# A change to a kernel

A Trainium2 kernel in Tile for eight cores. Each change is traced through the code before it is run; then its result is given, and at the end why.

## The inputs

From the reference program:

~~~python
kernel_name = 'mk_prb_d1_jaxref_r8_ab3474'
~~~

The reference program's inputs, by name, type and shape, before any split over the cores:

~~~text
L0_attn_x: bfloat16 [2, 512, 256]
L0_attn_Wq: bfloat16 [256, 256]
L0_attn_bq: bfloat16 [256]
L0_attn_Wk: bfloat16 [256, 256]
L0_attn_bk: bfloat16 [256]
L0_attn_Wv: bfloat16 [256, 256]
L0_attn_bv: bfloat16 [256]
L0_ffn_gate_w: bfloat16 [64, 256]
L0_ffn_w_gate_up: bfloat16 [64, 352, 256]
L0_ffn_w_down: bfloat16 [64, 256, 176]
L0_ffn_ws_gate_up: bfloat16 [704, 256]
L0_ffn_ws_down: bfloat16 [256, 352]
~~~

## The kernel

This version passes the check below.

~~~python
import numpy as np
import ml_dtypes
import concourse.bass as bass
import concourse.tile as tile
from concourse import mybir
from concourse.masks import make_identity
BF = mybir.dt.bfloat16
F32 = mybir.dt.float32
ACT = mybir.ActivationFunctionType
ALU = mybir.AluOpType
AX = mybir.AxisListType
RG = [list(range(8))]
ALL = ("core_a", "core_b", "hbm")
NT = 8
E = 8
SL = 32
F = 176
EPS_LN = 1e-5
EPS_TOPK = 1e-20
BIG = 256.0
def input_shard_spec():
    return {
        "L0_attn_Wq": (None, ALL),
        "L0_attn_Wk": (None, ALL),
        "L0_attn_Wv": (None, ALL),
        "L0_attn_bq": (ALL,),
        "L0_attn_bk": (ALL,),
        "L0_attn_bv": (ALL,),
        "L0_ffn_w_gate_up": (ALL, None, None),
        "L0_ffn_w_down": (ALL, None, None),
    }
def _bf(a):
    return np.ascontiguousarray(a, dtype=np.float32).astype(ml_dtypes.bfloat16)
CB_LT, CB_ON = 0, 128
def _const_bf():
    lt = (np.arange(128)[:, None] < np.arange(128)[None, :]).astype(np.float32)
    ones = np.full((128, 128), 1.0 / 256.0)
    return _bf(np.concatenate([lt, ones], axis=1))
def _const_iota():
    v = np.repeat(np.arange(SL) - BIG, 4 * E)
    return _bf(np.broadcast_to(v[None, :], (128, SL * 4 * E)))
def _const_head():
    betas = np.linspace(np.log2(1.0 / 32.0), np.log2(1.0 / 512.0), 8)
    g = 1.0 - np.exp2(betas)
    i = np.arange(128)
    out = np.zeros((8, 128, 132), np.float64)
    for h in range(8):
        d = (i[None, :] - i[:, None]).astype(np.float64)
        out[h, :, 0:128] = np.where(d >= 0, (g[h] ** -(i + 1.0))[:, None], 0.0)
        out[h, :, 128] = g[h] ** (i + 1.0)
        for r in range(3):
            out[h, :, 129 + r] = g[h] ** (127.0 - i + 128.0 * r)
    return out.reshape(8 * 128, 132).astype(np.float32)
def bc(ap, dims):
    return bass.AP(ap.tensor, ap.offset, [list(ap.ap[0])] + [list(d) for d in dims])
def kernel(tc: tile.TileContext, ins: dict, outs: list) -> None:
    nc = tc.nc
    x = ins["L0_attn_x"][:].flatten_outer_dims()
    out = outs[0][:].flatten_outer_dims()
    cb_d = nc.inline_tensor(_const_bf(), name="cbf")
    ci_d = nc.inline_tensor(_const_iota(), name="ciota")
    ch_d = nc.inline_tensor(_const_head(), name="chead")
    ET = mybir.EngineType
    with tc.sbuf_pool(name="sb", bufs=1) as sb, tc.psum_pool(name="ps", bufs=1) as ps:
        def mm(name, shape=(128, 512), dt=F32):
            return ps.tile(list(shape), dt, name=name, tag="mm", bufs=8)
        gw = sb.tile([64, 256], BF, name="gw")
        xt = [sb.tile([128, 4, 256], BF, name=f"xt{i}") for i in range(2)]
        xT = [sb.tile([128, 2, 512], BF, name=f"xT{i}") for i in range(2)]
        cb = sb.tile([128, 256], BF, name="cb")
        ci = sb.tile([128, SL, 4 * E], BF, name="ci")
        ch = sb.tile([128, 132], F32, name="ch")
        xo = sb.tile([128, 2, 128], BF, name="xo")
        wqkv = sb.tile([128, 2, 3, 32], BF, name="wqkv")
        bqkv = sb.tile([128, 3, 32], BF, name="bqkv")
        wgu = sb.tile([128, 2, E * 2 * F], BF, name="wgu")
        wdA = sb.tile([128, 1, E * 256], BF, name="wdA")
        wdB = sb.tile([128, 1, E * 256], BF, name="wdB")
        wsg = sb.tile([128, 2, 704], BF, name="wsg")
        wsd = sb.tile([128, 3, 256], BF, name="wsd")
        wgu_d = ins["L0_ffn_w_gate_up"][:].rearrange("e f h -> (e f) h")
        wd_d = ins["L0_ffn_w_down"][:].rearrange("e h f -> (e h) f")
        def load_wgu(p):
            nc.sync.dma_start_transpose(out=wgu[:, :, p * 704:(p + 1) * 704], in_=wgu_d[p * 704:(p + 1) * 704, :])
        order = tc.manual_schedule(engines={ET.PE, ET.Activation, ET.DVE, ET.Pool, ET.SP})
        order.__enter__()
        pid_dve = nc.vector.partition_id()
        pid_pe = nc.tensor.partition_id()
        fill = sb.tile([128, 512], BF, name="fill")
        negm = sb.tile([128, 1], BF, name="negm")
        eps_t = sb.tile([128, 1], F32, name="eps_t")
        nc.gpsimd.memset(fill[:], 0.0)
        def load_x(i, eng):
            eng.dma_start(out=xt[i][:], in_=x[512 * i:512 * i + 512, :].rearrange("(t p) h -> p t h", p=128))
        load_x(0, nc.sync)
        nc.scalar.dma_start(out=gw[:], in_=ins["L0_ffn_gate_w"][:])
        nc.scalar.preload_act_table_set("natural_log_exp_and_others")
        load_x(1, nc.sync)
        ident = sb.tile([128, 128], BF, name="ident")
        make_identity(nc, ident[:])
        nc.gpsimd.memset(negm[:], -1.0 / 256.0)
        nc.gpsimd.memset(eps_t[:], EPS_LN)
        pid_act = nc.scalar.partition_id()
        nc.scalar.dma_start(out=ch[:], in_=ch_d[bass.ds(pid_act * 128, 128), :])
        nc.gpsimd.dma_start(out=cb[:], in_=cb_d[:])
        nc.gpsimd.dma_start(out=ci[:], in_=ci_d[:].rearrange("p (s c) -> p s c", s=SL))
        for j, nm in enumerate(("Wq", "Wk", "Wv")):
            nc.gpsimd.dma_start(out=wqkv[:, :, j, :],
                                in_=ins["L0_attn_" + nm][:].rearrange("(k p) d -> p k d", p=128))
        load_wgu(0)
        nc.sync.dma_start_transpose(out=wdA[:], in_=wd_d[:, 0:128])
        nc.sync.dma_start_transpose(out=wdB[:], in_=wd_d[:, 48:176])
        for j, nm in enumerate(("bq", "bk", "bv")):
            nc.sync.dma_start(out=bqkv[:, j, :], in_=ins["L0_attn_" + nm][:].partition_broadcast(128))
        for p in range(1, 4):
            load_wgu(p)
        nc.sync.dma_start_transpose(out=wsg[:], in_=ins["L0_ffn_ws_gate_up"][:])
        for c, f0 in enumerate((0, 128, 224)):
            nc.sync.dma_start_transpose(out=wsd[:, c:c + 1, :], in_=ins["L0_ffn_ws_down"][:, f0:f0 + 128])
        lt = cb[:, CB_LT:CB_LT + 128]
        ones = cb[:, CB_ON:CB_ON + 128]
        Sbd = sb.tile([128, 2, 4, 32], BF, name="Sbd")
        nc.gpsimd.memset(Sbd[:], 0.0)
        pid_pool = nc.gpsimd.partition_id()
        mnp = [mm(f"mnp{i}", (128, 4)) for i in range(2)]
        mn = sb.tile([128, NT], F32, name="mn")
        def dummy(*n):
            w = mm("warm")
            for c in n:
                nc.tensor.matmul(w[:, 0:c], lhsT=fill[:, 0:128], rhs=fill[:, 0:c], start=True, stop=True)
        def means(i):
            for t in range(4):
                for k in range(2):
                    nc.tensor.matmul(mnp[i][:, t:t + 1], lhsT=xT[i][:, k, 128 * t:128 * t + 128], rhs=negm[:],
                                     start=(k == 0), stop=(k == 1))
        gj = sb.tile([64, 256], BF, name="gj")
        gmv = sb.tile([64, 1], F32, name="gmv")
        ghl = sb.tile([64, 2, 256], BF, name="ghl")
        sh = sb.tile([128, NT], F32, name="sh")
        def shift(i):
            nc.vector.tensor_scalar(sh[:, 4 * i:4 * i + 4], xt[i][:, :, 0], -0.0625, None, op0=ALU.mult)
        shift(0)
        nc.vector.tensor_scalar(gj[:], gw[:], 1.0 / 256.0, None, op0=ALU.mult, op1=ALU.add, accum_out=gmv[:])
        nc.vector.tensor_scalar(ghl[:, 0, :], gw[:], gmv[:, 0:1], None, op0=ALU.subtract)
        nc.vector.scalar_tensor_tensor(ghl[:, 1, :], in0=gw[:], scalar=gmv[:, 0:1], in1=ghl[:, 0, :],
                                       op0=ALU.subtract, op1=ALU.subtract)
        def turn(i):
            for k in range(2):
                for t in range(4):
                    nc.tensor.transpose(xtp[i][k][:, t, :], xt_(4 * i + t)[:, 128 * k:128 * k + 128], ident[:])
        def xt_(t):
            return xt[t // 4][:, t % 4, :]
        xtp = [[mm(f"xtp{i}{k}", (128, 4, 128), BF) for k in range(2)] for i in range(2)]
        gtp = mm("gtp", (128, 2, 2, 64), BF)
        dummy(512, 512, 256)
        turn(0)
        for q in range(2):
            for k in range(2):
                nc.tensor.transpose(gtp[:, q, k, :], ghl[:, q, 128 * k:128 * k + 128], ident[0:64, 0:64])
        turn(1)
        gT = sb.tile([128, 2, 2, 64], BF, name="gT")
        s2 = sb.tile([128, NT], F32, name="s2")
        dm = sb.tile([128, NT], F32, name="dm")
        var = sb.tile([128, NT], F32, name="var")
        rstd = sb.tile([128, NT], F32, name="rstd")
        nmr = sb.tile([128, NT], F32, name="nmr")
        lv = sb.tile([128, NT], F32, name="lv")
        junk = sb.tile([128, 256], BF, name="junk")
        def square(t):
            nc.scalar.activation(junk[:], xt_(t), ACT.Square, bias=sh[:, t:t + 1], scale=0.0625,
                                 accum_out=s2[:, t:t + 1])
        def var_of(i):
            c = slice(4 * i, 4 * i + 4)
            nc.gpsimd.tensor_scalar(dm[:, c], sh[:, c], 16.0, 0.0, op0=ALU.mult, op1=ALU.add)
            nc.gpsimd.tensor_tensor(dm[:, c], dm[:, c], mn[:, c], op=ALU.subtract)
            nc.gpsimd.tensor_tensor(dm[:, c], dm[:, c], dm[:, c], op=ALU.mult)
        def var_end(i):
            c = slice(4 * i, 4 * i + 4)
            nc.gpsimd.tensor_tensor(var[:, c], s2[:, c], dm[:, c], op=ALU.subtract)
        def rstd_of(i):
            c = slice(4 * i, 4 * i + 4)
            nc.scalar.activation(lv[:, c], var[:, c], ACT.Ln, bias=eps_t[:])
            nc.scalar.activation(rstd[:, c], lv[:, c], ACT.Exp, scale=-0.5)
        lg = [mm(f"lg{i}", (128, 4, 64)) for i in range(2)]
        def logits(i):
            for t in range(4):
                for q in range(4):
                    nc.tensor.matmul(lg[i][:, t, :], lhsT=xT[i][:, q % 2, t * 128:(t + 1) * 128],
                                     rhs=gT[:, q // 2, q % 2, :], start=(q == 0), stop=(q == 3))
        dve, act = nc.vector.tensor_copy, nc.scalar.copy
        def turned(i):
            for k in range(2):
                dve(xT[i][:, k, :], xtp[i][k][:].rearrange("p t c -> p (t c)"))
        def take_means(i):
            act(mn[:, 4 * i:4 * i + 4], mnp[i][:])
        for t in range(4):
            square(t)
        turned(0)
        shift(1)
        dve(gT[:], gtp[:])
        turned(1)
        means(0)
        logits(0)
        means(1)
        logits(1)
        square(4)
        take_means(0)
        var_of(0)
        var_end(0)
        square(5)
        take_means(1)
        var_of(1)
        square(6)
        rstd_of(0)
        square(7)
        t8 = sb.tile([128, NT, 8], F32, name="t8")
        mask = sb.tile([128, NT, E], BF, name="mask")
        posm = sb.tile([128, NT * E], BF, name="posm")
        P = sb.tile([128, SL, NT, E], BF, name="P")
        xn = sb.tile([128, NT, 256], BF, name="xn")
        qp = [mm(f"qp{b}", (128, 4, 3, 32)) for b in range(2)]
        posp = [mm(f"posp{i}", (128, 32)) for i in range(2)]
        def top(i):
            for t in range(4):
                nc.vector.max(out=t8[:, 4 * i + t, :], in_=lg[i][:, t, :])
            nc.vector.tensor_tensor(mask[:, 4 * i:4 * i + 4, :], lg[i][:, :, bass.ds(pid_dve * 8, 8)],
                                    bc(t8[:, 4 * i, 5:6], [[8, 4], [0, E]]), op=ALU.is_ge)
        def half(i):
            return mask[:, 4 * i:4 * i + 4, :].rearrange("p t e -> p (t e)")
        def slot_mm(i):
            nc.tensor.matmul(posp[i][:], lhsT=lt, rhs=half(i), start=True, stop=True)
        def slot(i):
            nc.vector.scalar_tensor_tensor(posm[:, 32 * i:32 * i + 32], in0=half(i), scalar=-BIG, in1=posp[i][:],
                                           op0=ALU.mult, op1=ALU.add)
        def onehot(i):
            nc.vector.tensor_tensor(P[:, :, 4 * i:4 * i + 4, :].rearrange("p s t e -> p s (t e)"),
                                    ci[:], bc(posm[:, 32 * i:32 * i + 1], [[0, SL], [1, 32]]),
                                    op=ALU.is_equal)
        def qkv_mm(b):
            for n in range(4):
                for k in range(2):
                    nc.tensor.matmul(qp[b][:, n].rearrange("p j d -> p (j d)"),
                                     lhsT=xT[b][:, k, n * 128:(n + 1) * 128], rhs=wc[:, k, :],
                                     start=(k == 0), stop=(k == 1))
        def norm(t, eng):
            if eng is nc.scalar:
                eng.activation(xn[:, t, :], xt_(t), ACT.Identity, bias=nmr[:, t:t + 1], scale=rstd[:, t:t + 1])
            else:
                eng.tensor_scalar(xn[:, t, :], xt_(t), mn[:, t:t + 1], rstd[:, t:t + 1], op0=ALU.add, op1=ALU.mult)
        top(0)
        slot_mm(0)
        slot(0)
        onehot(0)
        arg = sb.tile([128, NT, 70], F32, name="arg")
        ex = sb.tile([128, NT, 70], F32, name="ex")
        xg = sb.tile([128, 2, E, NT, SL], BF, name="xg")
        def gather(t, engs):
            gp = mm(f"gp{t}", (128, 2, E, SL))
            for k in range(2):
                nc.tensor.matmul(gp[:, k], lhsT=xn[:, t, k * 128:(k + 1) * 128],
                                 rhs=P[:, :, t, :].rearrange("p s e -> p e s"), start=True, stop=True)
            if len(engs) == 1:
                engs[0](xg[:, :, :, t, :], gp[:])
            else:
                for k in range(2):
                    engs[k](xg[:, k, :, t, :], gp[:, k])
        top(1)
        for t in (0, 1):
            norm(t, nc.gpsimd)
        dummy(512, 512, 512)
        gather(0, (act,))
        var_end(1)
        rstd_of(1)
        gather(1, (act,))
        slot_mm(1)
        for t in (2, 3):
            norm(t, nc.gpsimd)
        slot(1)
        onehot(1)
        wpm = sb.tile([128, 96], F32, name="wpm")
        wc = sb.tile([128, 2, 96], BF, name="wc")
        wp_ = mm("wmean", (128, 96))
        for k in range(2):
            nc.tensor.matmul(wp_[:], lhsT=ones, rhs=wqkv[:, k].rearrange("p j d -> p (j d)"),
                             start=(k == 0), stop=(k == 1))
        gather(2, (act,))
        nc.scalar.copy(wpm[:], wp_[:])
        gather(3, (act,))
        for t in (5, 7):
            norm(t, nc.gpsimd)
        for t in (4, 6):
            norm(t, nc.vector)
        nc.gpsimd.tensor_tensor(wc[:], wqkv[:].rearrange("p k j d -> p k (j d)"), bc(wpm[:], [[0, 2], [1, 96]]),
                                op=ALU.subtract)
        for t in (4, 5, 6, 7):
            gather(t, (dve,) if t in (4, 6) else (act,))
        nc.gpsimd.tensor_tensor(arg[:, :, 64:70], t8[:, :, 0:6], bc(t8[:, :, 0:1], [[8, NT], [0, 6]]),
                                op=ALU.subtract)
        nc.gpsimd.tensor_tensor(arg[:, :, 64:70], arg[:, :, 64:70], bc(rstd[:], [[1, NT], [0, 6]]), op=ALU.mult)
        for i in range(2):
            nc.vector.tensor_tensor(arg[:, 4 * i:4 * i + 4, 0:64], lg[i][:],
                                    bc(t8[:, 4 * i, 0:1], [[8, 4], [0, 64]]), op=ALU.subtract)
        nc.gpsimd.tensor_tensor(arg[:, :, 0:64], arg[:, :, 0:64], bc(rstd[:], [[1, NT], [0, 64]]), op=ALU.mult)
        nc.scalar.activation(ex[:], arg[:], ACT.Exp)
        nc.scalar.preload_act_table_set("silu_and_others")
        for hf in range(2):
            nc.scalar.dma_start(out=xo[:, hf, :],
                                in_=x[bass.ds((pid_act // 2) * 128 + 512 * hf, 128), bass.ds((pid_act % 2) * 128, 128)])
        wdAv = wdA[:, 0, :].rearrange("p (e h) -> p e h", e=E)
        wdBv = wdB[:, 0, :].rearrange("p (e h) -> p e h", e=E)
        hs = {}
        spare = []
        def bank(name, shape, dt=F32):
            if not spare:
                return mm(name, shape, dt)
            b = spare.pop(0)
            spare.append(b)
            ap = b[:].bitcast(dt)[:, 0:int(np.prod(shape[1:]))]
            names = "abcd"[:len(shape) - 1]
            return ap.rearrange(f"p ({' '.join(names)}) -> p {' '.join(names)}",
                                **{c: d for c, d in zip(names, shape[1:])})
        def gate_up(p, src, n, tag):
            for part in range(3):
                gu = bank(f"gu{tag}{p}{part}", (128, 2, 256))
                n_ = 112 if part == 1 else 128
                for half in range(2):
                    for k in range(2):
                        st_, sp_ = k == 0, k == 1
                        fo = half * F
                        if part < 2:
                            e = 2 * p + part
                            c0 = e * 352 + fo + (48 if part == 0 else 0)
                            nc.tensor.matmul(gu[0:n_, half, 0:n], lhsT=wgu[:, k, c0:c0 + n_], rhs=src(k, e),
                                             start=st_, stop=sp_)
                        else:
                            for q in range(2):
                                e = 2 * p + q
                                c0 = e * 352 + fo + (0 if q == 0 else 112)
                                nc.tensor.matmul(gu[64 * q:64 * q + 64, half, 0:n], lhsT=wgu[:, k, c0:c0 + 64],
                                                 rhs=src(k, e), start=st_, stop=sp_)
                hs[tag, p, part] = glu(gu[0:n_, 0, 0:n], gu[0:n_, 1, 0:n], n_, n, f"{tag}{p}{part}", tag[0])
        def glu(g, u, n_, n, nm, ring="m"):
            sg = sb.tile([128, 256], BF, name=f"sg{nm}", tag="sg" + ring, bufs=12)
            hh = sb.tile([128, 256], BF, name=f"hh{nm}", tag="hh" + ring, bufs=15)
            nc.scalar.activation(sg[0:n_, 0:n], g, ACT.Silu)
            nc.vector.tensor_tensor(hh[0:n_, 0:n], sg[0:n_, 0:n], u, op=ALU.mult)
            return hh
        def down(p, dst, n, tag, engs):
            yp = [bank(f"yp{tag}{2 * p + q}", (128, 2, 256)) for q in range(2)]
            halves = [(h, slice(h * 128, h * 128 + 128)) for h in range(n // 128)]
            for h, cs in halves:
                for q in range(2):
                    r = slice(64 * q, 64 * q + 64)
                    nc.tensor.matmul(yp[q][:, h, :], lhsT=hs[tag, p, 2][r, cs],
                                     rhs=(wdAv, wdBv)[q][r, 2 * p + q, :], start=(h == 0), stop=False,
                                     skip_group_check=True)
            for q in range(2):
                kk = 128 if q == 0 else 112
                for h, cs in halves:
                    nc.tensor.matmul(yp[q][:, h, :], lhsT=hs[tag, p, q][0:kk, cs],
                                     rhs=(wdBv, wdAv)[q][0:kk, 2 * p + q, :], start=False, stop=(h == n // 128 - 1),
                                     skip_group_check=True)
                engs[q](dst(2 * p + q), yp[q][:, 0:n // 128, :] if n > 128 else yp[q][:, 0, :])
        y = sb.tile([128, E, 2, 256], BF, name="y")
        def main_src(k, e):
            return xg[:, k, e].rearrange("p t s -> p (t s)")
        def main_dst(e):
            return y[:, e]
        xno = sb.tile([128, 2, 256], BF, name="xno")
        xoT = sb.tile([128, 2, 2, 128], BF, name="xoT")
        hsh = []
        def shared_t():
            xp = mm("xp", (128, 2, 2, 128), BF)
            for hf in range(2):
                for k in range(2):
                    nc.tensor.transpose(xp[:, k, hf, :], xno[:, hf, 128 * k:128 * k + 128], ident[:])
            nc.scalar.copy(xoT[:], xp[:])
        def shared_gate_up_mm(c):
            f0 = (0, 128, 224)[c]
            gu = mm(f"sgu{c}", (128, 2, 256))
            for half in range(2):
                for k in range(2):
                    c0 = 352 * half + f0
                    nc.tensor.matmul(gu[:, half, :], lhsT=wsg[:, k, c0:c0 + 128],
                                     rhs=xoT[:, k].rearrange("p a t -> p (a t)"), start=(k == 0), stop=(k == 1))
            return gu
        def shared_glu(c, gu):
            hsh.append(glu(gu[:, 0, :], gu[:, 1, :], 128, 256, f"s{c}"))
        qkv = sb.tile([128, 3, NT, 32], BF, name="qkv")
        qs = sb.tile([128, NT, 32], BF, name="qs")
        ksc = sb.tile([128, 3, NT, 32], BF, name="ksc")
        kqT = sb.tile([128, 4, 128], BF, name="kqT")
        sm = sb.tile([128, 2, 4, 128], BF, name="sm")
        ao = sb.tile([128, 8, 2, 32], BF, name="ao")
        def attn_qkv(b):
            for n in range(4):
                nc.vector.scalar_tensor_tensor(qkv[:, :, 4 * b + n, :], in0=qp[b][:, n],
                                               scalar=rstd[:, 4 * b + n:4 * b + n + 1], in1=bqkv[:],
                                               op0=ALU.mult, op1=ALU.add)
        def attn_prep():
            nc.gpsimd.tensor_scalar(qs[:], qkv[:, 0], ch[:, 128:129], 0.0, op0=ALU.mult, op1=ALU.add)
            for r_ in range(3):
                nc.gpsimd.tensor_scalar(ksc[:, r_], qkv[:, 1], ch[:, 129 + r_:130 + r_], 0.0,
                                        op0=ALU.mult, op1=ALU.add)
        def attn_transposes():
            tp = mm("tp", (128, 4, 128), BF)
            for b in range(2):
                nc.tensor.transpose(tp[:, b, :], qkv[:, 1, 4 * b:4 * b + 4, :].rearrange("p n d -> p (n d)"), ident[:])
            for b in range(2):
                nc.tensor.transpose(tp[:, 2 + b, :], qs[:, 4 * b:4 * b + 4, :].rearrange("p n d -> p (n d)"), ident[:])
            nc.scalar.copy(kqT[:], tp[:])
            Sp = mm("Sp", (128, 2, 32))
            for b in range(2):
                for n in range(1, 4):
                    for m in range(n):
                        nc.tensor.matmul(Sp[32 * n:32 * n + 32, b, :], lhsT=ksc[:, n - 1 - m, 4 * b + m, :],
                                         rhs=qkv[:, 2, 4 * b + m, :], start=(m == 0), stop=(m == n - 1))
            for n in range(1, 4):
                r = slice(32 * n, 32 * n + 32)
                nc.scalar.copy(Sbd[r, :, n, :], Sp[r, :, :])
        def attn_scores():
            scp = [mm(f"scp{n}", (128, 2, 128)) for n in range(4)]
            for b in range(2):
                for n in range(4):
                    r = slice(32 * n, 32 * n + 32)
                    nc.tensor.matmul(scp[n][:, b, :], lhsT=kqT[r, b, :], rhs=kqT[r, 2 + b, :], start=True, stop=True)
            for n in range(4):
                nc.vector.tensor_tensor(sm[:, :, n, :], scp[n][:], bc(ch[:, 0:128], [[0, 2], [1, 128]]), op=ALU.mult)
        def attn_out():
            ap = mm("ap", (128, 2, 4, 32))
            for b in range(2):
                nc.tensor.matmul(ap[:, b], lhsT=kqT[:, 2 + b, :], rhs=Sbd[:, b], start=(b == 0), stop=False,
                                 skip_group_check=True)
            for b in range(2):
                for n in range(4):
                    nc.tensor.matmul(ap[:, b, n, :], lhsT=sm[:, b, n, :], rhs=qkv[:, 2, 4 * b + n, :],
                                     start=False, stop=(b == 1 and n == 3), skip_group_check=True)
            for c in range(2):
                nc.scalar.copy(bc(ao[:, c, 0, 0:1], [[128, 4], [32, 2], [1, 32]]),
                               ap[:].rearrange("p b n d -> p n b d"))
        zs = sb.tile([128, NT], F32, name="zs")
        e6 = sb.tile([128, NT], F32, name="e6")
        rden = sb.tile([128, NT], F32, name="rden")
        cw = sb.tile([128, NT, E], F32, name="cw")
        comb = sb.tile([128, NT, E], BF, name="comb")
        Pw = sb.tile([128, 2, E, 4, SL], BF, name="Pw")
        S = sb.tile([128, 2, E, 128], BF, name="S")
        def combine():
            nc.vector.reduce_sum(zs[:], ex[:, :, 0:64], axis=AX.X)
            nc.vector.reduce_sum(e6[:], ex[:, :, 64:70], axis=AX.X)
            nc.vector.scalar_tensor_tensor(rden[:], in0=zs[:], scalar=EPS_TOPK, in1=e6[:], op0=ALU.mult, op1=ALU.add)
            nc.vector.reciprocal(rden[:], rden[:])
            nc.vector.reduce_max(mxf[:], cnt[:], axis=AX.X)
            nc.vector.tensor_scalar(mxi[:], mxf[:], 256.0, None, op0=ALU.mult)
            attn_prep()
            nc.gpsimd.tensor_tensor(cw[:], ex[:, :, bass.ds(pid_pool * 8, 8)], mask[:], op=ALU.mult)
            nc.gpsimd.tensor_tensor(comb[:], cw[:], bc(rden[:], [[1, NT], [0, E]]), op=ALU.mult)
        def own_rows():
            for hf in range(2):
                nc.gpsimd.tensor_copy(xno[:, hf, :],
                                      xn[:, bass.ds(pid_pool // 2 + 4 * hf, 1), :].rearrange("p o h -> p (o h)"))
        def weigh(hf, eng):
            eng.tensor_tensor(Pw[:, hf], P[:, :, 4 * hf:4 * hf + 4, :].rearrange("p s t e -> p e t s"),
                              bc(comb[:, 4 * hf, 0:1], [[1, E], [E, 4], [0, SL]]), op=ALU.mult)
            nc.sync.dma_start_transpose(out=S[:, hf], in_=Pw[:, hf].rearrange("p e t s -> p (e t s)"))
        def zero_rows():
            for e in range(0, E, 2):
                nc.gpsimd.memset(wdBv[0:16, e, :], 0.0)
        mxf = sb.tile([128, 1], F32, name="mxf")
        mxi = sb.tile([128, 1], mybir.dt.int32, name="mxi")
        cnt = mm("cnt", (128, 64))
        qkv_mm(0)
        qkv_mm(1)
        nc.tensor.matmul(cnt[:], lhsT=ones, rhs=mask[:].rearrange("p t e -> p (t e)"), start=True, stop=True)
        zero_rows()
        attn_qkv(0)
        attn_qkv(1)
        combine()
        gate_up(0, main_src, 256, "m")
        weigh(1, nc.gpsimd)
        gate_up(1, main_src, 256, "m")
        weigh(0, nc.vector)
        own_rows()
        nc.gpsimd.memset(wsd[0:32, 2, :], 0.0)
        gate_up(2, main_src, 256, "m")
        down(0, main_dst, 256, "m", (act, act))
        attn_transposes()
        gate_up(3, main_src, 256, "m")
        down(1, main_dst, 256, "m", (act, dve))
        attn_scores()
        shared_t()
        down(2, main_dst, 256, "m", (act, dve))
        attn_out()
        shared_glu(0, shared_gate_up_mm(0))
        down(3, main_dst, 256, "m", (dve, act))
        pb = sb.tile([128, NT, 256], BF, name="pb")
        def scatter(hf):
            op = [mm(f"op{hf}{g}", (128, 256)) for g in range(4)]
            for e in range(E):
                for g in range(4):
                    r = slice(32 * g, 32 * g + 32)
                    nc.tensor.matmul(op[g][:], lhsT=S[r, hf, e, :], rhs=y[r, e, hf, :],
                                     start=(e == 0), stop=(e == E - 1))
            return op
        def evacuate(hf, op):
            for g in range(4):
                (act if g % 2 else dve)(pb[:, 4 * hf + g, :], op[g][:])
        posf = sb.tile([128, 4 * E], F32, name="posf")
        P2 = sb.tile([128, SL, 4, E], BF, name="P2")
        Pw2 = sb.tile([128, E, 4, SL], BF, name="Pw2")
        S2 = sb.tile([128, E, 128], BF, name="S2")
        xg2 = sb.tile([128, 2, E, 4, SL], BF, name="xg2")
        y2 = sb.tile([128, E, 256], BF, name="y2")
        def extra_round(hf, n):
            nc.vector.tensor_scalar(posf[:], posm[:, 32 * hf:32 * hf + 32], float(-SL * n), None, op0=ALU.add)
            nc.vector.tensor_tensor(P2[:].rearrange("p s t e -> p s (t e)"), ci[:],
                                    bc(posf[:, 0:1], [[0, SL], [1, 32]]), op=ALU.is_equal)
            for t in range(4):
                gp = bank(f"gx{hf}{n}{t}", (128, 2, E, SL))
                for k in range(2):
                    nc.tensor.matmul(gp[:, k], lhsT=xn[:, 4 * hf + t, k * 128:(k + 1) * 128],
                                     rhs=P2[:, :, t, :].rearrange("p s e -> p e s"), start=True, stop=True)
                act(xg2[:, :, :, t, :], gp)
            nc.vector.tensor_tensor(Pw2[:], P2[:].rearrange("p s t e -> p e t s"),
                                    bc(comb[:, 4 * hf, 0:1], [[1, E], [E, 4], [0, SL]]), op=ALU.mult)
            for q in range(2):
                sp = bank(f"sx{hf}{n}{q}", (128, 4, 128), BF)
                for e in range(4):
                    nc.tensor.transpose(sp[:, e, :], Pw2[:, 4 * q + e].rearrange("p t s -> p (t s)"), ident[:])
                dve(S2[:, 4 * q:4 * q + 4, :], sp)
            for p in range(4):
                tag = f"x{hf}{n}"
                gate_up(p, lambda k, e: xg2[:, k, e].rearrange("p t s -> p (t s)"), 128, tag)
                down(p, lambda e: y2[:, e, :], 128, tag, (act, dve))
            for g in range(4):
                r = slice(32 * g, 32 * g + 32)
                ox = bank(f"ox{hf}{n}{g}", (128, 256))
                for e in range(E):
                    nc.tensor.matmul(ox, lhsT=S2[r, e, :], rhs=y2[r, e, :], start=(e == 0), stop=(e == E - 1))
                nc.vector.tensor_tensor(pb[:, 4 * hf + g, :], pb[:, 4 * hf + g, :], ox, op=ALU.add)
        def extra(hf):
            with tc.If(mx > SL):
                for n in range(1, 128 // SL):
                    extra_round(hf, n)
        ra = sb.tile([128, 8, 2, 32], BF, name="ra")
        rp = [sb.tile([128, 8, 128], BF, name=f"rp{hf}") for hf in range(2)]
        fo_ = [sb.tile([128, 128], BF, name=f"fo{hf}") for hf in range(2)]
        fa = [sb.tile([128, 8, 128], BF, name=f"fa{hf}") for hf in range(2)]
        def fin_a(hf):
            fin = mm(f"fin{hf}", (128, 128))
            nc.tensor.matmul(fin[:], lhsT=ident[:], rhs=xo[:, hf, :], start=True, stop=False)
            nc.tensor.matmul(fin[:], lhsT=ident[:], rhs=ra[:, bass.ds((pid_pe % 2) * 4, 4), hf, :], start=False, stop=False)
            return fin
        def fin_b(hf):
            for r in range(8):
                nc.tensor.matmul(fin[hf][:], lhsT=ident[:], rhs=rp[hf][:, r, :], start=False, stop=(hf == 1 and r == 7))
        def fin_c(hf):
            for c in range(3):
                nc.tensor.matmul(fin[hf][:], lhsT=hsh[c][:, 128 * hf:128 * hf + 128],
                                 rhs=wsd[:, c, bass.ds((pid_pe % 2) * 128, 128)], start=False, stop=(hf == 0 and c == 2))
        with tc.collective(replica_groups=RG, shared_outs=[ra[:], rp[0][:], rp[1][:], fa[0][:], fa[1][:]],
                           sems=5) as cc:
            s1, s2, s3, s4, s5 = cc.sems
            i1 = cc.remote_dma_broadcast_einops(ra[:].rearrange("p r a d -> p r (a d)"),
                                                ao[:].rearrange("p r a d -> p r (a d)"), remote_sem=s1,
                                                rearrange="R p S f -> S p R f")
            op = scatter(0)
            evacuate(0, op)
            op = scatter(1)
            spare += [mm(f"spare{i}") for i in range(2)]
            sgu = [shared_gate_up_mm(c) for c in (1, 2)]
            mx = nc.values_load(mxi[0:1, 0:1], engines=[ET.PE, ET.Activation, ET.DVE], min_val=0, max_val=128)
            i2 = []
            for hf in range(2):
                if hf == 1:
                    evacuate(1, op)
                extra(hf)
                i2.append(cc.remote_dma_broadcast_einops(
                    rp[hf][:], pb[:, 4 * hf:4 * hf + 4, :].rearrange("p t (q f) -> p (t q) f", q=2),
                    remote_sem=(s2, s3)[hf], rearrange="R p S f -> S p R f"))
            for c in (1, 2):
                shared_glu(c, sgu[c - 1])
            cc.wait_inc(s1, i1, acquire=[ra[:]])
            fin = [fin_a(hf) for hf in range(2)]
            i3 = []
            for hf in range(2):
                cc.wait_inc((s2, s3)[hf], i2[hf], acquire=[rp[hf][:]])
                fin_b(hf)
                if hf == 0:
                    fin_c(0)
                    fin_c(1)
                nc.vector.tensor_copy(fo_[hf][:], fin[hf][:])
                i3.append(cc.remote_dma_broadcast_einops(fa[hf][:], fo_[hf][:], remote_sem=(s4, s5)[hf],
                                                         repeat="R p f -> S p R f"))
            for hf in range(2):
                cc.wait_inc((s4, s5)[hf], i3[hf], acquire=[fa[hf][:]])
                nc.sync.dma_start(out=out[512 * hf:512 * hf + 512, :].rearrange("(t p) f -> p t f", p=128),
                                  in_=fa[hf][:].rearrange("p (t q) f -> p t (q f)", q=2))
        order.__exit__(None, None, None)
~~~

## The check

Each version is built for the chip and then run in the instruction-level simulator with its race detector on. The run must end, and the outputs must be finite and agree with the reference within bounds. A version can fail by a data race, a semaphore race, a deadlock, NaN or inf, wrong values, a read of memory that it has not written, or a refusal by the build. The simulator fills memory that was never written with NaN and refuses most reads of bytes that still belong to an earlier tile. Tile gives a tile its slot at its first write; tiles of one tag take their slots in the order in which the code first writes them, while other ready work may be reordered; a deadlock over slots is found when the kernel is built.

## Change 1, to the kernel above

~~~diff
--- before.py
+++ after.py
@@ -121,6 +121,9 @@
         ones = cb[:, CB_ON:CB_ON + 128]
         Sbd = sb.tile([128, 2, 4, 32], BF, name="Sbd")
         nc.gpsimd.memset(Sbd[:], 0.0)
+        thr = sb.tile([128, 128 // SL - 1], F32, name="thr")
+        for r in range(1, 128 // SL):
+            nc.gpsimd.memset(thr[:, r - 1:r], SL * r / 256.0)
         pid_pool = nc.gpsimd.partition_id()
         mnp = [mm(f"mnp{i}", (128, 4)) for i in range(2)]
         mn = sb.tile([128, NT], F32, name="mn")
@@ -451,7 +454,8 @@
             nc.vector.scalar_tensor_tensor(rden[:], in0=zs[:], scalar=EPS_TOPK, in1=e6[:], op0=ALU.mult, op1=ALU.add)
             nc.vector.reciprocal(rden[:], rden[:])
             nc.vector.reduce_max(mxf[:], cnt[:], axis=AX.X)
-            nc.vector.tensor_scalar(mxi[:], mxf[:], 256.0, None, op0=ALU.mult)
+            nc.vector.tensor_scalar(nxc[:], thr[:], mxf[:, 0:1], None, op0=ALU.is_lt, op1=ALU.add, accum_out=nxf[:])
+            nc.vector.tensor_copy(nxi[:], nxf[:])
             attn_prep()
             nc.gpsimd.tensor_tensor(cw[:], ex[:, :, bass.ds(pid_pool * 8, 8)], mask[:], op=ALU.mult)
             nc.gpsimd.tensor_tensor(comb[:], cw[:], bc(rden[:], [[1, NT], [0, E]]), op=ALU.mult)
@@ -467,7 +471,9 @@
             for e in range(0, E, 2):
                 nc.gpsimd.memset(wdBv[0:16, e, :], 0.0)
         mxf = sb.tile([128, 1], F32, name="mxf")
-        mxi = sb.tile([128, 1], mybir.dt.int32, name="mxi")
+        nxc = sb.tile([128, 128 // SL - 1], F32, name="nxc")
+        nxf = sb.tile([128, 1], F32, name="nxf")
+        nxi = sb.tile([128, 1], mybir.dt.int32, name="nxi")
         cnt = mm("cnt", (128, 64))
         qkv_mm(0)
         qkv_mm(1)
@@ -512,7 +518,7 @@
         xg2 = sb.tile([128, 2, E, 4, SL], BF, name="xg2")
         y2 = sb.tile([128, E, 256], BF, name="y2")
         def extra_round(hf, n):
-            nc.vector.tensor_scalar(posf[:], posm[:, 32 * hf:32 * hf + 32], float(-SL * n), None, op0=ALU.add)
+            nc.vector.tensor_scalar(posf[:], posf[:], float(-SL), None, op0=ALU.add)
             nc.vector.tensor_tensor(P2[:].rearrange("p s t e -> p s (t e)"), ci[:],
                                     bc(posf[:, 0:1], [[0, SL], [1, 32]]), op=ALU.is_equal)
             for t in range(4):
@@ -539,9 +545,9 @@
                     nc.tensor.matmul(ox, lhsT=S2[r, e, :], rhs=y2[r, e, :], start=(e == 0), stop=(e == E - 1))
                 nc.vector.tensor_tensor(pb[:, 4 * hf + g, :], pb[:, 4 * hf + g, :], ox, op=ALU.add)
         def extra(hf):
-            with tc.If(mx > SL):
-                for n in range(1, 128 // SL):
-                    extra_round(hf, n)
+            nc.vector.tensor_copy(posf[:], posm[:, 32 * hf:32 * hf + 32])
+            with tc.For_i(0, nx):
+                extra_round(hf, 1)
         ra = sb.tile([128, 8, 2, 32], BF, name="ra")
         rp = [sb.tile([128, 8, 128], BF, name=f"rp{hf}") for hf in range(2)]
         fo_ = [sb.tile([128, 128], BF, name=f"fo{hf}") for hf in range(2)]
@@ -569,7 +575,7 @@
             op = scatter(1)
             spare += [mm(f"spare{i}") for i in range(2)]
             sgu = [shared_gate_up_mm(c) for c in (1, 2)]
-            mx = nc.values_load(mxi[0:1, 0:1], engines=[ET.PE, ET.Activation, ET.DVE], min_val=0, max_val=128)
+            nx = nc.values_load(nxi[0:1, 0:1], min_val=0, max_val=128 // SL - 1)
             i2 = []
             for hf in range(2):
                 if hf == 1:
~~~

### Trace

1. Hunks, in order.
 - New fp32 tile `thr`, [128, 3], filled by three Pool memsets.
 - `combine` drops `mxi` and computes `nxc`, `nxf` and `nxi` on DVE.
 - The tile declarations follow: `nxc` [128, 3], `nxf` [128, 1], and `nxi` [128, 1] int32.
 - `extra_round` steps `posf` in place by -32.
 - `extra` seeds `posf` from `posm`, then runs `tc.For_i(0, nx)` around one traced round in place of an `If` around three.
 - `values_load` reads `nxi`, names no engines, and is bounded 0..3.

2. Thresholds. `SL * r / 256.0` for r = 1, 2, 3 gives 0.125, 0.25 and 0.375, in columns 0, 1 and 2. `range(1, 128 // SL)` covers exactly the three columns of `thr`, so no column keeps NaN. The memsets write SBUF from Pool, which is legal.

3. Is `mxf` in the same unit? `ones` holds 1/256 and `mask` holds 0 or 1, so `cnt` is count/256, exact in fp32, and equal on every partition. A count of 32 gives 0.125; 0.125 < 0.125 is false, so nx = 0. A count of 33 gives one true compare, so nx = 1. A count of 64 gives 1, 65 gives 2, 97 gives 3 and 128 gives 3. That is the number of 32-slot rounds beyond the first, and the bound of 3 holds.

4. Is the new compare legal? The operand `mxf[:, 0:1]` is a per-partition fp32 scalar in SBUF and the data is fp32 in SBUF. The form with `None`, `op1=ALU.add` and `accum_out` is the one that produces `gmv`, where it sums over the free dimension; here it sums 0/1 values into an fp32 `nxf`. No low-precision accumulation arises.

5. Does DVE read `mxf` too early? The Trainium skill's Vector engine page says that a statistic used as the next instruction's scalar is read stale without a semaphore. These are tile accesses with a read-after-write dependency, and Tile emits the wait for such an edge. The same applies to `nxf` into `tensor_copy(nxi[:], nxf[:])`, which turns 0..3 into int32 exactly. `thr` comes from Pool far earlier and is also tracked.

6. Names. `combine` is defined above `nxc`, `nxf` and `nxi`, but it is called after those assignments, so the closure finds them. `mxi` has no remaining reader; its single use became `nxi`. `mx` was read only in `extra`, which now reads `nx`, bound before the first call of `extra(hf)`.

7. Slot arithmetic. `posm` holds pos - 256 for a selected token and pos otherwise, with integers of magnitude up to 256, exact in bf16. The copy to fp32 `posf` is exact.
 - Trip 0: `posf` = posm - 32, the old n = 1.
 - Trip 1: posm - 64, the old n = 2.
 - Trip 2: posm - 96, the old n = 3.
 A selected token at pos 70 gives -186, -218 and -250. `ci` covers -256..-225, so only trip 1's start value must match: -250 lies inside that range and -218 does not.

8. That last remark needs correction. Starting from 70 - 256 = -186, trip 0 gives -218, trip 1 gives -250 and trip 2 gives -282. Trip 1 matches s = 6, which is 70 - 64. An unselected token has pos - 96 ≥ -96, which never matches. The decrement stands before `P2` is built, so trip 0 does not repeat the first 32 slots.

9. Does hf = 1 inherit the old `posf`? `nc.vector.tensor_copy(posf[:], posm[:, 32 * hf:32 * hf + 32])` stands outside the loop and runs for each hf. With nx = 0 `posf` is merely written and `pb` stays as evacuated, which is correct since every count is at most 32.

10. Loop-carried buffers. `posf` and `pb` are meant to carry. `P2`, `Pw2`, `S2`, `xg2` and `y2` are wholly rewritten each trip before being read. The `hh` tiles of parts 0 and 1 have 112 or 128 rows, and `down` reads `[0:kk]` with matching 128 or 112. For q = 1, n_ = 112 equals kk = 112. No row is read unwritten.

11. PSUM in a repeated body. `bank` rotates two `spare` tiles in Python. One round calls it 4 + 2 + 4·(3 + 2) + 4 = 30 times, an even number, and each trip begins on the same bank as the trace. Even an odd count would be closed by the back edge, which drains and runs all-engine barriers. `op` of scatter(1) holds 4 banks, `sgu` 2 and `spare` 2: eight in all, inside `bufs=8`. scatter(0)'s four were evacuated before.

12. The `spare` tiles are first written inside the loop, so their slots are given there. The former holders were read by `evacuate(0, op)` or earlier work on ACT and DVE, none of which waits for anything behind the loop. No slot cycle appears.

13. Rings in the body: twelve `sgx` tiles against `bufs=12`, and twelve `hhx` tiles against `bufs=15`. Every reader is in the same body, `down(p)` directly after `gate_up(p)`. The second loop reuses slots whose readers all finished in the first. The shared tiles use rings `sgs` and `hhs`, so `hsh` is not overwritten.

14. Engines. The body uses PE, ACT and DVE, but the back edge is an all-engine barrier, so Pool and SP need the trip count too. `values_load` without `engines` leaves its default unseen; it plausibly loads on every engine, which suits the loop.

15. Could the loop disturb the exchange? Broadcast i1 is outstanding at the first loop, and i2[0] at the second. Cores may have different nx, but the body holds no remote DMA and no wait on s1..s5, so no peer is needed per trip. Whether a semaphore reset touches an outstanding send's count, and whether a loop is accepted inside `tc.collective` and `manual_schedule`, rests on builder code not printed. The stated rule is that Tile generates all semaphores, loop resets included. The waits on s1..s5 stand after both loops with unchanged counts.

16. The zero-trip case is the likely one, since the average count is 128·6/64 = 12. Whether the loop tests before its first trip is not shown. A spurious trip with all counts at most 32 adds zeros to `pb`, which is harmless.

17. Weighing. The counting, the slot shift, buffer reuse and bank parity all close. The riskiest new access is the in-place `posf` across trips, closed by the seed copy before each loop and the barrier on the back edge. The residual risk is the dynamic loop among outstanding remote DMAs, first as a build refusal, then as a semaphore race or deadlock. No printed line leads to either, so the forecast is that the version will pass.

Verdict before the run: it passes the check (chance of passing: 64 in 100).

### Result

The version passed the check.

## Why change 1 passed

A near version read memory that it had not written, or went out of bounds:

~~~text
concourse.bass_interp.WorkerFailure: Worker process crashed during simulation: 1 (exit code 1), 2 (exit code 1), 3 (exit code 1), 4 (exit code 1), 5 (exit code 1), 6 (exit code 1), 7 (exit code 1), 8 (exit code 1)
Worker 1 raised RuntimeError: Attempt to read data for sbuf tensor thr_393 (id: 66) accessed memory that's uninitialized
(The other workers' errors are in this exception's `raised`, and on stderr.)
~~~

From that version to this one:

~~~diff
--- before.py
+++ after.py
@@ -122,4 +122,7 @@
         Sbd = sb.tile([128, 2, 4, 32], BF, name="Sbd")
         nc.gpsimd.memset(Sbd[:], 0.0)
+        thr = sb.tile([128, 128 // SL - 1], F32, name="thr")
+        for r in range(1, 128 // SL):
+            nc.gpsimd.memset(thr[:, r - 1:r], SL * r / 256.0)
         pid_pool = nc.gpsimd.partition_id()
         mnp = [mm(f"mnp{i}", (128, 4)) for i in range(2)]
@@ -469,5 +472,4 @@
                 nc.gpsimd.memset(wdBv[0:16, e, :], 0.0)
         mxf = sb.tile([128, 1], F32, name="mxf")
-        thr = sb.tile([128, 128 // SL - 1], F32, name="thr")
         nxc = sb.tile([128, 128 // SL - 1], F32, name="nxc")
         nxf = sb.tile([128, 1], F32, name="nxf")
@@ -485,6 +487,4 @@
         gate_up(1, main_src, 256, "m")
         weigh(0, nc.vector)
-        for r in range(1, 128 // SL):
-            nc.gpsimd.memset(thr[:, r - 1:r], SL * r / 256.0)
         own_rows()
         nc.gpsimd.memset(wsd[0:32, 2, :], 0.0)
~~~

`combine()` reads `thr` on DVE: `nc.vector.tensor_scalar(nxc[:], thr[:], mxf[:, 0:1], ...)`. Its result becomes `nx`, the trip count of both `tc.For_i(0, nx)` loops. The change could most easily have broken here, because Tile orders a read only after writes already traced. The passing version traces `nc.gpsimd.memset(thr[:, r - 1:r], SL * r / 256.0)` for r = 1, 2, 3 right after the memset of `Sbd`, well before `combine()`. All three columns are written, and the read on the other engine gets its wait.

In the near version the same memsets stood between `weigh(0, nc.vector)` and `own_rows()`, after the call of `combine()`. The read then had no earlier write to depend on, and the later memsets could only be ordered behind it. The message names `thr_393` as uninitialized in Worker 1, and all eight workers crashed. It does not name the reading instruction, but the compare in `combine` is the only reader of `thr` in the code. The deciding rule, that dependencies follow the order in which the code traces accesses, comes from Tile's tracking of access history. The message fits it. What the near version would compute on a chip was not run.

The rest holds too: thresholds 0.125, 0.25 and 0.375 against count/256 give one trip per extra 32 slots, and `posf` is seeded anew for each `hf`.

The trace in hindsight. The forecast was right. Step 5 touched the deciding point with "`thr` comes from Pool far earlier", but gave it one clause, and step 17 named `posf` as the riskiest access instead.

Step 7 is false in "gives -186, -218 and -250": the trips give -218, -250 and -282, as step 8 corrected. Step 13 is false in "The shared tiles use rings `sgs` and `hhs`": `shared_glu` passes no ring, so the default "m" gives `sgm` and `hhm`. `hhm` holds 12 main tiles plus 3 shared, which is 15 against `bufs=15`, so each has a slot of its own.

Steps 14, 15 and 16 leaned on unprinted builder code. The pass settles that the build accepts this loop there and that the simulator found no race or deadlock in it.

To carry over. When a new constant tile feeds a helper such as `combine`, check that its fills are traced before the helper is called, not merely before or after its definition; fills traced after the read leave it uninitialized even on another engine.
